# A change to a kernel

A Trainium2 kernel in raw Bass. Each change is traced through the code before it is run; then its result is given, and at the end why.

## The inputs

From the reference program:

~~~python
kernel_name = 'mk_gnn_ffn_d1_gnn_r8_ab3d14'
~~~

The reference program's inputs, by name, type and shape:

~~~text
x: float32 [12500, 256]
src: int32 [212500]
dst: int32 [212500]
L0_gnn_W: float32 [256, 256]
L0_gnn_att_src: float32 [4, 64]
L0_gnn_att_dst: float32 [4, 64]
L0_gnn_bias: float32 [256]
L0_gnn_ln_gamma: float32 [256]
L0_gnn_ln_beta: float32 [256]
L0_ffn_Wr: float32 [256, 8]
L0_ffn_br: float32 [8]
L0_ffn_W1: float32 [8, 256, 512]
L0_ffn_b1: float32 [8, 512]
L0_ffn_W2: float32 [8, 512, 256]
L0_ffn_b2: float32 [8, 256]
L0_ffn_gamma: float32 [256]
L0_ffn_beta: float32 [256]
~~~

## The kernel

This version passes the check below. Parts that the changes do not touch are left out, as marked.

~~~python
from contextlib import ExitStack
import math
import concourse.bass as bass
from concourse import mybir
F32 = mybir.dt.float32
BF16 = mybir.dt.bfloat16
I16 = mybir.dt.int16
I32 = mybir.dt.int32
U32 = mybir.dt.uint32
ALU = mybir.AluOpType
ACT = mybir.ActivationFunctionType
X = mybir.AxisListType.X
P = 128
TILES = 14
EARLY = 10
ACT_TILES = 4
CHUNK = TILES * P
GATHERS = TILES - 1
X_BATCH = 3
X_LAG = 5
X_SLOT = GATHERS // X_BATCH * X_BATCH
X_FIRST = 9
X_AHEAD = 8
WALK = 5
RING = 4
ROWS_RING = 4
PAIR_RING = 4
TOP16 = (1 << 15) - 1
NEG_SLOPE, LN_EPS, DEN_EPS = 0.2, 1e-5, 1e-16
ROOT_SEED = 1597463007.0
BIG = 1e30
CAPACITY_FACTOR = 1.25
GROUP = 512
def sure_rounds(chunks):
    return ((chunks | RING - 1) - 3) // RING
def sizes(N, E):
    chunks = -(-E // CHUNK)
    sure = sure_rounds(chunks)
    steps = chunks + N // P + 1
    steps = max(0, -(-(steps - 3 - sure * RING) // (RING * WALK))) * RING * WALK + sure * RING + 3
    blocks = -(-(N + P) // (2 * P)) * 2
    groups = -(-N // GROUP)
    return chunks, steps, blocks, groups
class At:
    def __init__(self, k, mul, off):
        self.k, self.mul, self.off = k, mul, off
    def number(self, lead=0):
        return self.k * self.mul + (self.off + lead)
    def slot(self, lead=0, ring=None):
        return (self.off + lead) % (ring or self.mul)
    def landed(self, dmas, lead=0, ring=None):
        ring = ring or self.mul
        return self.k * (16 * dmas * (self.mul // ring)) + 16 * dmas * ((self.off + lead) // ring + 1)
class Ticks:
    def __init__(self, sem, names, back):
        self.sem, self.names, self.back, self.at = sem, names.split(), back, 0
        assert len(set(self.names)) == len(self.names)
    def mark(self, name, ins):
        assert self.names[self.at % len(self.names)] == name, (name, self.names[self.at % len(self.names)])
        self.at += 1
        ins.then_inc(self.sem, 1)
    def value(self, name, at, lead=0):
        n = len(self.names)
        return at.k * (n * at.mul) + ((at.off + lead + self.back) * n + self.names.index(name) + 1)
    def wait(self, eng, name, at, lead=0):
        eng.wait_ge(self.sem, self.value(name, at, lead))
    def skip(self, eng, names, at):
        i = self.names.index(names[0])
        assert self.names[i:i + len(names)] == list(names) and self.at % len(self.names) == i
        eng.wait_ge(self.sem, self.value(names[0], at) - 1)
        eng.sem_inc(self.sem, len(names))
        self.at += len(names)
    def credit(self, eng, ahead=(), rounds=0):
        full = self.back - (rounds or bool(ahead))
        self.at = self.names.index(ahead[0]) if ahead else 0
        eng.sem_inc(self.sem, len(self.names) * full + self.at)
    def rest(self, eng, ahead, then=None):
        n, a = self.names.index(then[0]) if then else len(self.names), self.at
        assert self.names[a - len(ahead):a] == list(ahead)
        if a < n:
            eng.wait_ge(self.sem, len(self.names) * (self.back - 1) + a)
            eng.sem_inc(self.sem, n - a)
        self.at = n if then else 0
def build(nc, x, src_t, dst, W, att_src, att_dst, g_bias, g_gamma, g_beta, Wr, br, W1, b1, W2, b2,
          f_gamma, f_beta, out, N, E):
    D = x.shape[1]
    H, C = att_src.shape
    NE, _, F = W1.shape
    KD, KF = D // P, F // P
    chunks, STEPS, BLOCKS, GROUPS = sizes(N, E)
    SURE = sure_rounds(chunks)
    HC1 = H * (C + 1)
    ONE, AS, AD = HC1, HC1 + 1, HC1 + 1 + H
    TW = AD + H
    LAST_TILES = min(GATHERS, -(-(E - (chunks - 1) * CHUNK) // P))
    LAST_ROWS = min(P, E - (chunks - 1) * CHUNK - (LAST_TILES - 1) * P)
    LAST_LATE = LAST_TILES > EARLY
    R5 = 1 + H
    SR = R5 * TILES
    SHIFT, HAS = HC1, HC1 + H
    AW = HAS + 1
    SCHED, TAB_LEAD = 256, 2
    assert N + 2 * P <= TOP16
    assert STEPS + 8 <= SCHED and SR <= P and D == H * C
    QB = GROUP // P
    PAIRS = BLOCKS // 2
    PAIR = 2 * P
    LOADED = PAIRS // PAIR_RING * PAIR_RING + 3
    SCHED_AT = (3 * PAIR_RING, 9 * PAIR_RING, 11 * PAIR_RING)
    IDX_AT = range(SCHED_AT[2], SCHED_AT[2] + RING + 1)
    assert IDX_AT[-1] <= PAIRS // PAIR_RING * PAIR_RING
    assert PAIRS >= 12 * PAIR_RING and LOADED * 2 <= BLOCKS + ROWS_RING - 1
    QL = -(-(N - (GROUPS - 1) * GROUP) // P)
    XO_ROWS = (GROUPS + 1) * GROUP
    with ExitStack() as ctx:
        def sb(name, shape, dt=F32):
            return ctx.enter_context(nc.sbuf_tensor(name, shape, dt))
        def sem(name):
            return ctx.enter_context(nc.semaphore(name))
        bank = [ctx.enter_context(nc.psum_tensor(f"bank{i}", [P, 512], F32)) for i in range(8)]
        table = nc.dram_tensor("table", [BLOCKS * P, TW], F32, kind="Internal").ap()
        dst16 = nc.dram_tensor("dst16", [chunks * CHUNK], I16, kind="Internal").ap()
        x_src = nc.dram_tensor("x_src", [chunks * P, D], F32, kind="Internal").ap()
        x_mid = nc.dram_tensor("x_mid", [XO_ROWS, D], F32, kind="Internal").ap()
        xn_rows = nc.dram_tensor("xn_rows", [XO_ROWS, D], F32, kind="Internal").ap()
        xn_cols = nc.dram_tensor("xn_cols", [KD, P, XO_ROWS], F32, kind="Internal").ap()
# ... lines 127 to 151 left out
        idx = [sb(f"idx{i}", [P, TILES], I32) for i in range(RING)]
        dst_s = sb("dst_s", [SR, 2, P], I16)
        dst_b = sb("dst_b", [P, 2, CHUNK], I16)
        tab_w = sb("tab_w", [P, RING, TW])
# ... lines 156 to 164 left out
        oh_b = sb("oh_b", [P, TILES, P], BF16)
        ohT = sb("ohT", [P, 2, TILES, P + 2], BF16)
        wcur = sb("wcur", [P, 2, 2])
        node = sb("node", [P, 2])
        sel = sb("sel", [P, RING])
        newseg = sb("newseg", [SR, 2, P + 1])
        pen = sb("pen", [SR, 2, P])
        asrc = sb("asrc", [P, SR])
        runmax = sb("runmax", [SR, P])
        lastmax = sb("lastmax", [SR, P])
        last_p = sb("last_p", [P, TILES, 3, R5], BF16)
        last_r = sb("last_r", [P, TILES, R5])
        node_v = sb("node_v", [P, TILES, R5])
        nohas = sb("nohas", [P, TILES])
        mtile = sb("mtile", [P, TILES, H])
        mnode = sb("mnode", [P, H])
        zn = sb("zn", [P, H])
# ... lines 182 to 191 left out
        r_m = sb("r_m", [1, 2, H])
        r_d = sb("r_d", [1, 2 * H])
        r_f = sb("r_f", [1, 2 * H])
        r_c = sb("r_c", [1, HC1])
# ... lines 196 to 203 left out
        ln2 = sb("ln2", [P, 4])
        xn = sb("xn", [P, 2, D])
        xn_t = sb("xn_t", [P, 2, KD, P])
        turn_by = sb("turn_by", [P, RING, P + 1])
# ... lines 208 to 226 left out
        def part(flat, at, *shape):
            names = "abcd"[:len(shape)]
            assert at + math.prod(shape) <= flat.shape[1]
            return flat[:, at:at + math.prod(shape)].rearrange(
                f"p ({' '.join(names)}) -> p {' '.join(names)}", **dict(zip(names, shape)))
# ... lines 232 to 237 left out
        fxn = part(flat_msg, 2 * TILES * HC1 - 3 * QB * D, 3, QB, D)
        assert 2 * TILES * HC1 - 3 * QB * D >= max(TILES * HC1, 2 * KF * GROUP)
        slot_size, n_w = TILES * TW, 2 * KD * F
        EP = chunks * TILES
# ... lines 242 to 256 left out
        s_att = sem("s_att")
        s_aff = sem("s_aff")
        s_x = [sem(f"s_x{i}") for i in range(PAIR_RING)]
        s_tab = [sem(f"s_tab{i}") for i in range(PAIR_RING)]
        s_pad = sem("s_pad")
        s_sched = sem("s_sched")
        s_wide = sem("s_wide")
        s_narrow = sem("s_narrow")
        s_dst16 = sem("s_dst16")
        s_idx = [sem(f"s_idx{i}") for i in range(RING)]
        s_dst = [sem(f"s_dst{i}") for i in range(2)]
        s_rows = [sem(f"s_rows{i}") for i in range(RING)]
        s_win = [sem(f"s_win{i}") for i in range(RING)]
        s_xidx = sem("s_xidx")
        s_xrow = [sem(f"s_xrow{i}") for i in range(x_ring)]
        s_xsrc = [sem(f"s_xsrc{i}") for i in range(x_ring)]
        s_xrest = sem("s_xrest")
        s_xe = [sem(f"s_xe{i}") for i in range(2)]
        s_mid = sem("s_mid")
        s_xn = sem("s_xn")
        s_fwr = sem("s_fwr")
        s_fw1 = [[sem(f"s_fw1_{i}_{half}") for half in range(2)] for i in range(2)]
        s_fb1 = sem("s_fb1")
        s_fw2 = sem("s_fw2")
        s_fx = [sem(f"s_fx{i}") for i in range(3)]
        s_stored = sem("s_stored")
        s_const = sem("s_const")
        s_pool = sem("s_pool")
        s_setup = sem("s_setup")
        s_once = sem("s_once")
        s_exp = sem("s_exp")
        s_nested = sem("s_nested")
        s_granted = sem("s_granted")
        s_dve_held = sem("s_dve_held")
        s_sp_held = sem("s_sp_held")
        s_turn = sem("s_turn")
        p1_pe = Ticks(sem("p1_pe"), "T* R0 R1", 4)
        p1_dve = Ticks(sem("p1_dve"), "xT* stats* mv*", 4)
        p1_act = Ticks(sem("p1_act"), "row0 lg0 row1 lg1 ln* rstd*", 4)
        MSGS = [f"msg{i}" for i in range((TILES - ACT_TILES) // 2)]
        dve2 = Ticks(sem("dve2"), """
            EDGE_V self_z ZE self_l LE SEL* D MASK* DMIN self_d LAST_HI* LAST_R* LAST_MID* MPEN* LAST_LO* st_m msg0 mv_m msg1 msg2 msg3 r_t msg4
            wcur^ r_sc newseg^ r_mn node^ r_d1 r_d pen^ xn NODE_V* RUNMAX^ NOHAS* LASTMAX^ MTILE* ohT0^ MNODE* AD* MAXSELF* ohT^ ZN*
            accshift SHIFT* mergedshift HI* REST* MID* merged0 merged1 LO* merged2 merged3 den rden
            biased0 biased1 biased2 biased3 st xstat mv gam xvar zsum normed xmid""", 6)
        FIRST_ROW = 6
        act2 = Ticks(sem("act2"), """oh_b* we we_act carry msgs0 ln2 y2 asrc^ msgs rexp acc carried nT oh* xrow xT wself selfm ln1 y1 xln xrstd""", 6)
        pe2 = Ticks(sem("pe2"), "nodemax* agg lT^ nT xrow xT lastT^ turned^ expand* carry half", 6)
        fin = At(0, 1, 0)
        fin_dve = Ticks(sem("fin_dve"), "st_m mv_m xn", 0)
        fin_act = Ticks(sem("fin_act"), "ln2 y2 nT", 0)
        ROOT = "v vh seed sq0 t0 r0 sq1 t1 r1 sq2 t2 rstd".split()
        HID = [f"h{i}" for i in range(2 * KF)]
        dve3 = Ticks(sem("dve3"), "res b2 st2 mv2 " + " ".join(ROOT) + " gam normed out", 2)
        act3 = Ticks(sem("act3"), " ".join(HID), 2)
        pe3 = Ticks(sem("pe3"), " ".join(HID) + " out", 2)
        sp3 = Ticks(sem("sp3"), "stored", 3)
        psX = [bank[i][:, :].rearrange("p (b k n) -> p b k n", b=2, k=KD) for i in (0, 1)]
        psH = [bank[i][:, 0:D + 2 * H] for i in (2, 3, 6, 7)]
        psW = bank[4][:, 0:D + 2 * H]
        psS = bank[5]
        psT, psR, psM = bank[0][0:SR, 0:P], bank[0][:, P:P + SR], bank[0][:, P + SR:P + 4 * SR]
        psO = [bank[i][:, :].bitcast(BF16)[:, 0:TILES // 2 * P] for i in (1, 2)]
        psE = bank[3][:, 0:3 * 2 * H * TILES]
        psA = bank[4][:, 0:HC1]
        psC = bank[5][0:1, 0:AW]
        psXT = [bank[5][:, 320:320 + P], bank[6][:, 328:328 + P]]
        psXR = bank[6][:, 64:64 + D + H]
        psV = bank[6][:, 0:TILES * H].rearrange("p (t h) -> p t h", h=H)
        psN = bank[7][:, 0:KD * (P + 1)].rearrange("p (k n) -> p k n", k=KD)
        psU = [bank[i][:, :] for i in (2, 3, 4, 5)]
        psY = [bank[i][:, :].rearrange("p (q d) -> p q d", d=D) for i in (6, 7)]
        N_ATT = 3
        N_WX = N_ATT + 1
        N_LOWS = N_WX + 10
        N_DIAG = N_LOWS + 1 + 2 * 9 + 4
        N_SETUP = N_DIAG + 2
        N_MEAN = N_SETUP + 2 + 1
        N_PICKED = N_MEAN + 13
        N_EXP = [N_MEAN + 3, N_PICKED + 2, N_PICKED + 7]
        N_TOP = N_EXP[2] + 3
        N_EXPERT = N_TOP + 5
        WTOP = 9
        pads = [(r, min(P, XO_ROWS - r)) for r in range(N, XO_ROWS, P)]
        col_pads = [(r, min(D, XO_ROWS - r)) for r in range(N, XO_ROWS, D)]
        block = ctx.enter_context(nc.Block())
        def row(v):
            return v.rearrange("(a d) -> a d", a=1)
        def head_cols(ap):
            return ap.rearrange("p (h c) -> p h c", h=H)
        def over(ap, n):
            return ap.unsqueeze(len(ap.shape)).to_broadcast([*ap.shape, n])
        def hold(eng, counted, at=None):
            if at is None or not isinstance(at.k, int):
                eng.sem_inc(counted, 1)
        def four(k, step):
            for j in range(RING):
                step(At(k, RING, j + 1), -2, 5)
        def far_rounds(eng, total, step, long=False, left=0):
            end = left * RING + 3
            with eng.If(total > SURE * RING + 3):
                with eng.Fori(SURE - left, (STEPS - 3) // RING - left, WALK) as far:
                    with eng.If(far * RING + end < total):
                        with nc.Fori(far, far + WALK, engines=[eng.engine], hint_back_edge=long) as k:
                            with eng.If(k * RING + end < total):
                                four(k, step)
                        hold(eng, s_nested)
        def walk(eng, total, step, long=False, **final):
            early = eng.value_load(tot_i[0:1, 1:2], min_val=(SURE - 1) * RING + 3, max_val=STEPS - RING)
            for j in range(-4, 1):
                step(At(0, RING, j), -j, 5)
            for n in range(1, (SURE - 1) * RING + 1):
                step(At(0, RING, n), -2, 5)
            far_rounds(eng, total, step, long, left=1)
            for j in range(RING):
                step(At(early // RING, RING, j + 1), -2, 5, **(final if j == RING - 1 else {}))
        def among(lo, hi):
            return [lo <= lag <= hi for lag in (-2, -1, 0, 1, 2, 3, 4, 5)]
        def behind(total):
            return [At(total // RING, RING, j) for j in (1, 2, 3)]
        def each_pair(begin, end):
            return [At(p // PAIR_RING, PAIR_RING, p % PAIR_RING) for p in range(begin, end)]
        def pair_ahead(c):
            return (c - X_AHEAD) * PAIRS // chunks
        def stage(c):
            c = (c + x_turn * X_BATCH) % (x_ring * X_BATCH)
            return (c // X_SLOT + 1) * slot_size + c % X_SLOT * D
        def parts_of(slot):
            return [len(x_parts) - x_ring + (slot - 1) * slot_parts + j for j in range(slot_parts)]
        def x_rows_out(part):
            return (x_src.rearrange("(q i) d -> q (i d)", i=chunks)[:, part.start * D:part.stop * D],
                    flat_rows[:, bass.ds(stage(part.start), (part.stop - part.start) * D)])
        def x_taken(eng):
            for i in range(len(x_parts) - x_ring, len(x_parts)):
                eng.wait_ge(s_xrow[i % x_ring], 16 * sum(p.stop - p.start for p in x_parts[i % x_ring::x_ring]))
                hold(eng, s_nested)
        def x_left(eng, parts):
            for i in parts:
                eng.wait_ge(s_xsrc[i % x_ring], 16 * (i // x_ring + 1))
                hold(eng, s_nested)
        def rows_landed(at, lead):
            return at.landed(GATHERS, lead)
        def steps_to_run(eng):
            eng.wait_ge(s_setup, N_SETUP)
            return eng.value_load(tot_i[0:1, 0:1], min_val=SURE * RING + 3, max_val=STEPS)
        @block.sync
        def _(sp):
            sp.dma_start(wx[:, :, 0:D], W.rearrange("(k p) n -> p k n", p=P)).then_inc(s_w, 16)
            def load_pair(at, lead):
                sp.dma_start(x_in[:, at.slot(lead), :, :],
                             x[bass.ds(at.number(lead) * PAIR, PAIR), :].rearrange("(p b) d -> p b d", b=2))\
                  .then_inc(s_x[at.slot(lead)], 16)
# ... lines 409 to 418 left out
            def store_pair(at, lead):
                p1_act.wait(sp, "lg1", at, lead)
                hold(sp, s_sp_held, at)
                sp.dma_start(table[bass.ds(at.number(lead) * PAIR, PAIR), :].rearrange("(p b) c -> p b c", b=2),
                             row_out[:, at.slot(lead), :, :]).then_inc(s_tab[at.slot(lead)], 16)
            def store_x(i):
                landed = sum(p.stop - p.start for p in x_parts[i % x_ring:i + 1:x_ring])
                sp.wait_ge(s_xrow[i % x_ring], 16 * landed)
                hold(sp, s_sp_held)
                sp.dma_start(*x_rows_out(x_parts[i])).then_inc(s_xsrc[i % x_ring], 16)
            def pair(at, more, stores=True):
                if more:
                    p1_pe.wait(sp, "T*", at, -2)
                    hold(sp, s_sp_held, at)
                    p1_dve.wait(sp, "stats*", at, -2)
                    hold(sp, s_sp_held, at)
                    load_pair(at, 3)
                if stores:
                    store_pair(at, -1)
                for i, p in enumerate(x_parts):
                    if max(pair_ahead(p.stop - 1), 0) + X_LAG == at.number():
                        store_x(i)
            def pairs(begin, end):
                for at in each_pair(begin, end):
                    pair(at, True)
            held = {}
            def entry(which, at, lead, most):
                n = at.number(lead)
                if not isinstance(at.k, int):
                    return sp.value_load(step_tab[0:1, which, bass.ds(TAB_LEAD + n, 1)], min_val=0, max_val=most)
                if (which, n) not in held:
                    held[which, n] = sp.value_load(step_tab[0:1, which, TAB_LEAD + n:TAB_LEAD + n + 1], min_val=0, max_val=most)
                return held[which, n]
            def load_edges(at):
                slot = at.slot(1)
                c = entry(1, at, 5, chunks - 1)
                sp.dma_start(idx[slot][:, :], src_t[bass.ds(c * P, P), :]).then_inc(s_idx[slot], 16)
            def load_dst(slot, c):
                sp.dma_start(dst_s[:, slot, :], dst16.rearrange("(t o e) -> t o e", o=1, e=P)
                             [bass.ds(c * TILES, TILES), :, :].to_broadcast([TILES, R5, P])).then_inc(s_dst[slot], 16)
                sp.dma_start(dst_b[:, slot, :], dst16.rearrange("(a e) -> a e", e=CHUNK)
                             [bass.ds(c, 1), :].to_broadcast([P, CHUNK])).then_inc(s_dst[slot], 16)
            def load_window(at, lead):
                slot = at.slot(lead)
                w = entry(0, at, lead, N)
                sp.dma_start(tab_w[:, slot, :], table[bass.ds(w, P), :]).then_inc(s_win[slot], 16)
                sp.dma_start(x_w[:, slot, :], x[bass.ds(w, P), :]).then_inc(s_win[slot], 16)
            def store_xn(at, slot):
                w = entry(0, at, 0, N)
                sp.dma_start(xn_rows[bass.ds(w, P), :], xn[:, slot, :]).then_inc(s_xn, 16)
                sp.dma_start(xn_cols[:, :, bass.ds(w, P)].rearrange("k p n -> p k n"), xn_t[:, slot, :, :])\
                  .then_inc(s_xn, 16)
            def load_x(slot, c):
                sp.dma_start(xe[:, slot, :], x_src[bass.ds(c * P, P), :]).then_inc(s_xe[slot], 16)
            def step(at, lo, hi):
                before, prev, own, ahead, far, to_row, to_turn, to_load = among(lo, hi)
                if to_load:
                    dve2.wait(sp, "xstat", at, -1)
# ... lines 477 to 480 left out
                if ahead:
                    sp.wait_ge(s_rows[at.slot(1)], rows_landed(at, 1))
                    hold(sp, s_sp_held, at)
                    load_edges(at)
                if far:
                    dve2.wait(sp, "ohT^", at)
                    hold(sp, s_sp_held, at)
                    load_dst(at.slot(0, 2), entry(1, at, 4, chunks - 1))
# ... lines 489 to 498 left out
                if before:
                    sp.wait_ge(s_xn, at.k * (32 * RING) + 32 * (at.off + 1))
                    hold(sp, s_sp_held, at)
                    dve2.wait(sp, "xn", at)
                    hold(sp, s_sp_held, at)
                    act2.wait(sp, "nT", at)
# ... lines 505 to 557 left out
            def load_rows(at, lead, to, rows_of):
                sp.dma_start(to[:, at.slot(lead), :, :],
                             rows_of[bass.ds(at.number(lead) * GROUP, GROUP), :].rearrange("(q p) d -> p q d", p=P))\
                  .then_inc(s_fx[at.slot(lead)], 16)
            def load_cols(at, lead):
                sp.dma_start(fxT[:, at.slot(lead), :, :],
                             xn_cols[:, :, bass.ds(at.number(lead) * GROUP, GROUP)].rearrange("k p n -> p k n"))\
                  .then_inc(s_fx[at.slot(lead)], 16)
            def load_group(at, lead):
                load_cols(at, lead)
                load_rows(at, lead, fxn, xn_rows)
                load_rows(at, lead, fx, x_mid)
# ... lines 570 to 638 left out
        def _(pool):
# ... lines 640 to 649 left out
            def gather_x(c):
                i, r = divmod(c, X_BATCH)
                if r == 0 and i >= x_ring:
                    pool.wait_ge(s_xsrc[i % x_ring], 16 * (i // x_ring))
                    hold(pool, s_granted)
                if c >= X_AHEAD:
                    p1_pe.wait(pool, "T*", each_pair(pair_ahead(c), PAIRS)[0])
                pool.indirect_dma_start(flat_rows[:, bass.ds(stage(c), D)], None, x,
                                        bass.IndirectOffsetOnAxis(ap=x_idx[:, c * TILES + GATHERS:(c + 1) * TILES], axis=0),
                                        bounds_check=None, oob_is_err=False).then_inc(s_xrow[i % x_ring], 16)
# ... lines 660 to 669 left out
            def gather(at, lo, hi, repeated=False, cell=0, tiles=GATHERS):
# ... lines 671 to 690 left out
                for t in range(GATHERS):
                    if t == FIRST_ROW:
                        if not first_row:
                            pe2.wait(pool, "lT^", at, -2)
                        if repeated:
                            pool.tensor_tensor(turn[:, cell + 1:cell + 2], turn[:, 2:3], turn[:, 2:3], ALU.add).then_inc(s_turn, 1)
# ... lines 697 to 707 left out
        def _(pe):
# ... lines 709 to 713 left out
            def transpose_pair(at, lead):
                pe.wait_ge(s_x[at.slot(lead)], at.landed(1, lead))
                p1_dve.wait(pe, "xT*", at, lead - 3)
                for b in range(2):
                    for k in range(KD):
                        mm = pe.transpose(psX[(at.off + lead) % 2][:, b, k, :],
                                          x_in[:, at.slot(lead), b, k * P:(k + 1) * P], ident[:, :])
                p1_pe.mark("T*", mm)
# ... lines 722 to 728 left out
            def pair(at, more):
                if more:
                    transpose_pair(at, 1)
                else:
                    p1_pe.skip(pe, ["T*"], at)
                p1_dve.wait(pe, "xT*", at, -1)
                for b in range(2):
                    p1_act.wait(pe, ("lg0", "lg1")[b], at, -2)
                    for k in range(KD):
                        mm = pe.matmul(psH[at.off % 2 * 2 + b], xT[:, at.off % 2, b, k, :], wx[:, k, :],
                                       start=(k == 0), stop=(k == KD - 1))
                    p1_pe.mark(("R0", "R1")[b], mm)
            def pairs(begin, end):
                for at in each_pair(begin, end):
                    pair(at, True)
# ... lines 744 to 762 left out
            def step(at, lo, hi, late=True, before_carry=0):
                s, q = at.slot(0, 2), at.slot(-1, 2)
                before, prev, own, ahead, far, to_row, to_turn, to_load = among(lo, hi)
                def sums(tiles, of, lead):
                    for t in tiles:
                        if t == TILES - ACT_TILES:
                            act2.wait(pe, "msgs0", at, lead)
                        elif t == TILES - ACT_TILES // 2:
                            act2.wait(pe, "msgs", at, lead)
                        elif t % 2 == 0 and t // 2 < len(MSGS):
                            dve2.wait(pe, MSGS[t // 2], at, lead)
                        mm = pe.matmul(psA, oh[:, of, t, :], msg[:, of, t, :], start=(t == 0), stop=(t == TILES - 1))
                    return mm
# ... lines 776 to 797 left out
                if before:
                    dve2.wait(pe, "xn", at)
                    dve2.wait(pe, "zsum", at, -1)
                    for k in range(KD):
# ... lines 802 to 824 left out
                if far:
                    dve2.wait(pe, "LASTMAX^", at)
                    pe2.mark("lastT^", pe.matmul(psR, lastmax[:, :], ident[0:SR, 0:SR], start=True, stop=True))
                    dve2.wait(pe, "ohT^", at)
                    act2.wait(pe, "oh*", at)
                    for t in range(TILES):
# ... lines 831 to 887 left out
            def last_group(at, at3):
# ... lines 889 to 906 left out
                pe3.mark("out", mm)
            fin_dve.wait(pe, "xn", fin)
            dve2.wait(pe, "zsum", over_last)
            for k in range(KD):
# ... lines 911 to 917 left out
            pe.wait_ge(s_setup, N_TOP)
            pe.matmul(bank[5][:, 0:2], ones[0:1, :], rt[0:1, WTOP, 0:2], start=True, stop=True).then_inc(s_once, 1)
            pe.wait_ge(s_setup, N_TOP + 1)
            with pe.Fori(0, (GROUPS - 1) // 6) as k:
# ... lines 922 to 925 left out
        def _(act):
# ... lines 927 to 937 left out
            def pair_rstd(at, lead):
                s = at.slot(lead)
                p1_dve.wait(act, "mv*", at, lead - 1)
                p1_act.mark("ln*", act.activation(y1[:, s, :, 0], mv1[:, s, :, 1], ACT.Ln, bias=eps[:, 0:1]))
                p1_act.wait(act, "ln*", at, lead - 1)
                p1_act.mark("rstd*", act.activation(y1[:, s, :, 1], y1[:, s, :, 0], ACT.Exp, scale=-0.5))
# ... lines 944 to 964 left out
            def step(at, lo, hi, late=True, missing=0):
                s, q = at.slot(0, 2), at.slot(-1, 2)
                before, prev, own, ahead, far, to_row, to_turn, to_load = among(lo, hi)
                def copy_one_hots(to):
                    half = TILES // 2
                    for i in range(2):
                        ins = act.activation(to[:, i * half:(i + 1) * half, :],
                                             psO[i].rearrange("p (t n) -> p t n", n=P), ACT.Copy)
                    return ins
                def messages(tiles, name):
                    for t in tiles:
                        for h in range(H):
                            ins = act.activation(head_cols(msg[:, s, t, :])[:, h, :],
                                                 head_cols(rows[:, at.slot(), t, 0:HC1])[:, h, :], ACT.Copy,
                                                 scale=we[:, t, h:h + 1])
                    act2.mark(name, ins)
                middle = TILES - ACT_TILES // 2
                if ahead:
                    pe2.wait(act, "turned^", at, -1)
                    pe2.wait(act, "nodemax*", at, -1)
                    act2.mark("oh_b*", copy_one_hots(oh_b[:, :, :]))
                else:
# ... lines 987 to 1010 left out
                if far:
                    act.wait_ge(s_rows[at.slot(2)], rows_landed(at, 2) - 16 * missing)
                    act2.wait(act, "xrow", at, -1)
                    pe2.wait(act, "lT^", at, -1)
                    act2.mark("asrc^", act.activation(asrc[:, :].rearrange("p (t r) -> p t r", r=R5),
                                                      rows[:, at.slot(2), :, ONE:AD], ACT.Copy))
# ... lines 1017 to 1022 left out
                if prev:
                    dve2.wait(act, "r_d", at)
                    act2.mark("rexp", act.activation(r_f[:, :], r_d[:, :], ACT.Exp))
                    pe2.wait(act, "agg", at)
# ... lines 1027 to 1047 left out
                if to_row:
# ... lines 1049 to 1051 left out
                    act.activation(head_cols(row13[:, 0:HC1])[:, :, 0:C], head_cols(psXR[:, 0:D]), ACT.Copy,
                                   scale=xln[:, 1:2])
                    act2.mark("xrow", act.activation(row13[:, AS:AD], psXR[:, D:D + H], ACT.Copy, scale=xln[:, 1:2]))
                else:
                    act2.skip(act, ["xrow"], at)
# ... lines 1057 to 1105 left out
            def group(at, n):
                for f in range(2 * KF):
                    e, fk = divmod(f, KF)
                    pe3.wait(act, HID[f], at)
                    if f == 0:
                        pe3.wait(act, "out", at, -1)
                    act3.mark(HID[f], act.activation(hT[:, f, 0:n], psU[f % len(psU)][:, 0:n], ACT.Gelu,
                                                     bias=b1_sb[:, e, fk:fk + 1]))
# ... lines 1114 to 1119 left out
        def _(dve):
            done = [0]
            def link(ins):
                done[0] += 1
                ins.then_inc(s_setup, 1)
                dve.wait_ge(s_setup, done[0])
# ... lines 1126 to 1140 left out
            def prepare_next(p):
                prepare(At(p // PAIR_RING, PAIR_RING, p % PAIR_RING), 1)
# ... lines 1143 to 1146 left out
            dve.memset(row_out[:, :, :, :], 1.0).then_inc(s_pool, 1)
            dve.memset(newseg[:, :, :], 1.0).then_inc(s_pool, 1)
            dve.memset(acc[:, :], 1.0).then_inc(s_pool, 1)
            dve.memset(carry[:, :], 0.0).then_inc(s_pool, 1)
# ... lines 1151 to 1236 left out
            def step(at, lo, hi):
                s, q = at.slot(0, 2), at.slot(-1, 2)
                s4, q4, n4 = at.slot(), at.slot(-1), at.slot(1)
                before, prev, own, ahead, far, to_row, to_turn, to_load = among(lo, hi)
                left_out = []
                def settle():
                    if left_out:
                        dve2.skip(dve, left_out, at)
                        left_out.clear()
                def done(name):
                    if name not in left_out:
                        dve2.wait(dve, name, at)
                def mark(on, name, make):
                    if on:
                        settle()
                        dve2.mark(name, make())
                    else:
                        left_out.append(name)
                def head(ap, h):
                    return head_cols(ap)[:, h, :]
                def one_hots(half):
                    t = slice(half * TILES // 2, (half + 1) * TILES // 2)
                    return dve.tensor_scalar(ohT[:, s, t, 0:P], dst_b[:, s, :].rearrange("p (t n) -> p t n", n=P)[:, t, :],
                                             node[:, s:s + 1], None, ALU.is_equal)
                def message(name):
                    t = 2 * MSGS.index(name)
                    mark(own, name, lambda: dve.tensor_tensor(
                        msg[:, s, t:t + 2, :].rearrange("p t (h c) -> p t h c", h=H),
                        rows[:, s4, t:t + 2, 0:HC1].rearrange("p t (h c) -> p t h c", h=H),
                        over(psV[:, t:t + 2, :], C + 1), ALU.mult))
                def row_stats():
                    if to_turn:
                        dve.wait_ge(s_xe[at.slot(4, 2)], at.landed(1, 4, 2))
                    mark(to_turn, "xstat", lambda: dve.bn_stats(xst[:, :], xe[:, at.slot(4, 2), :]))
                def row_variance():
                    done("xstat")
                    hold(dve, s_dve_held, at)
                    act2.wait(dve, "xln", at, -1)
                    hold(dve, s_dve_held, at)
                    mark(to_turn, "xvar", lambda: dve.bn_aggr(xmv[:, :], xst[:, :]))
                if lo > 2:
# ... lines 1278 to 1283 left out
                    return
                r_sc, r_mn = r_m[:, 0, :], r_m[:, 1, :]
                pr, part = psR.rearrange("p (t r) -> p t r", r=R5), [last_p[:, :, i, :] for i in range(3)]
                if own:
                    pe2.wait(dve, "expand*", at, -1)
                mark(own, "EDGE_V", lambda: dve.tensor_reduce(
                    edge_v[:, :, :], psE.rearrange("p (t a r) -> p t r a", a=3, r=2 * H), X, ALU.add))
                act2.wait(dve, "wself", at, -1)
                mark(own, "self_z", lambda: dve.tensor_tensor(zs[:, :], tab_w[:, s4, AS:AD], tab_w[:, s4, AD:TW], ALU.add))
                done("EDGE_V")
                mark(own, "ZE", lambda: dve.tensor_tensor(ze[:, :, :], rows[:, s4, :, AS:AD], edge_v[:, :, 0:H], ALU.add))
                done("self_z")
                mark(own, "self_l", lambda: dve.scalar_tensor_tensor(
                    out=zs[:, :], in0=zs[:, :], scalar=NEG_SLOPE, in1=zs[:, :], op0=ALU.mult, op1=ALU.max))
                done("ZE")
                mark(own, "LE", lambda: dve.scalar_tensor_tensor(
                    out=ze[:, :, :], in0=ze[:, :, :], scalar=NEG_SLOPE, in1=ze[:, :, :], op0=ALU.mult, op1=ALU.max))
                pe2.wait(dve, "carry", at, -2)
                mark(ahead, "SEL*", lambda: dve.tensor_tensor(
                    sel[:, n4:n4 + 1], node[:, q:q + 1], wcur[:, q, 1:2], ALU.is_equal))
                done("LE")
                act2.wait(dve, "we_act", at, -1)
                mark(own, "D", lambda: dve.tensor_tensor(le[:, :, :], ze[:, :, :], edge_v[:, :, H:], ALU.subtract))
                pe2.wait(dve, "nT", at, -1)
                mark(ahead, "MASK*", lambda: dve.tensor_tensor(
                    turn_by[:, n4, P:P + 1], node[:, q:q + 1], wcur[:, q, 1:2], ALU.is_lt))
                done("D")
                mark(own, "DMIN", lambda: dve.tensor_scalar(le[:, :, :], le[:, :, :], 0.0, None, ALU.min))
# ... lines 1312 to 1314 left out
                if ahead:
                    pe2.wait(dve, "lastT^", at, -1)
                    pe2.wait(dve, "nodemax*", at, -1)
                mark(ahead, "LAST_HI*", lambda: dve.tensor_copy(part[0], pr))
                done("LAST_HI*")
                mark(ahead, "LAST_R*", lambda: dve.tensor_tensor(last_r[:, :, :], pr, part[0], ALU.subtract))
                mark(ahead, "LAST_MID*", lambda: dve.tensor_tensor(part[1], pr, part[0], ALU.subtract))
                mark(ahead, "MPEN*", lambda: dve.tensor_scalar(mpen[:, n4:n4 + 1], turn_by[:, n4, P:P + 1], BIG, -BIG, ALU.mult, ALU.add))
                done("LAST_MID*")
                mark(ahead, "LAST_LO*", lambda: dve.tensor_tensor(part[2], last_r[:, :, :], part[1], ALU.subtract))
                mark(before, "st_m", lambda: dve.bn_stats(st2[:, :], x_o[:, s, 0:D]))
                if own:
                    act2.wait(dve, "we", at)
                    pe2.wait(dve, "agg", at, -1)
                message(MSGS[0])
                done("st_m")
                hold(dve, s_dve_held, at)
                mark(before, "mv_m", lambda: dve.bn_aggr(x_o[:, s, D:D + 2], st2[:, :]))
                for name in MSGS[1:4]:
                    message(name)
                if prev:
                    act2.wait(dve, "carry", at)
                mark(prev, "r_t", lambda: dve.tensor_scalar(r_t[:, :], carry[:, HAS:HAS + 1], BIG, -BIG, ALU.mult, ALU.add))
                message(MSGS[4])
                mark(far, "wcur^", lambda: dve.tensor_copy(wcur[:, s, :], w_tab[:, bass.ds(at.number(2), 2)]))
                done("r_t")
                mark(prev, "r_sc", lambda: dve.tensor_scalar(r_sc, carry[:, SHIFT:HAS], r_t[:, 0:1], None, ALU.add))
                if far:
                    dve.wait_ge(s_dst[s], at.landed(2, 2, 2))
                mark(far, "newseg^", lambda: dve.tensor_tensor(
                    newseg[:, s, 1:P], dst_s[:, s, 1:P], dst_s[:, s, 0:P - 1], ALU.not_equal))
                done("r_sc")
                mark(prev, "r_mn", lambda: dve.tensor_tensor(r_mn, r_sc, adsh[0:1, q4, H:], ALU.max))
                done("wcur^")
                mark(far, "node^", lambda: dve.tensor_tensor(node[:, s:s + 1], iota_col[:, :], wcur[:, s, 0:1], ALU.add))
                done("r_mn")
                mark(prev, "r_d1", lambda: dve.tensor_tensor(r_d[:, 0:H], r_sc, r_mn, ALU.subtract))
                mark(prev, "r_d", lambda: dve.tensor_tensor(r_d[:, H:], adsh[0:1, q4, H:], r_mn, ALU.subtract))
                done("newseg^")
                mark(far, "pen^", lambda: dve.tensor_scalar(pen[:, s, :], newseg[:, s, 0:P], -BIG, None, ALU.mult))
                if before:
                    act2.wait(dve, "y2", at)
                    pe2.wait(dve, "nT", at, -2)
                    dve.wait_ge(s_xn, at.k * (32 * RING) + 32 * at.off)
                mark(before, "xn", lambda: dve.tensor_scalar(
                    xn[:, s, :], x_o[:, s, 0:D], x_o[:, s, D:D + 1], ln2[:, 3:4], ALU.subtract, ALU.mult))
                if ahead or far:
                    pe2.wait(dve, "lT^", at)
                mark(ahead, "NODE_V*", lambda: dve.tensor_reduce(
                    node_v[:, :, :], psM.rearrange("p (t a r) -> p t r a", a=3, r=R5), X, ALU.add))
                if far:
                    pe2.wait(dve, "lastT^", at, -1)
                done("pen^")
                mark(far, "RUNMAX^", lambda: dve.tensor_tensor_scan(runmax[:, :], pen[:, s, :], psT, -BIG, ALU.add, ALU.max))
                done("NODE_V*")
                mark(ahead, "NOHAS*", lambda: dve.tensor_scalar(nohas[:, :], node_v[:, :, 0], BIG, -BIG, ALU.mult, ALU.add))
                done("RUNMAX^")
                mark(far, "LASTMAX^", lambda: dve.tensor_tensor(lastmax[:, :], runmax[:, :], newseg[:, s, 1:P + 1], ALU.mult))
                done("NOHAS*")
                mark(ahead, "MTILE*", lambda: dve.tensor_tensor(
                    mtile[:, :, :], node_v[:, :, 1:R5], over(nohas[:, :], H), ALU.add))
                if far:
                    pe2.wait(dve, "expand*", at, -1)
                    pe2.wait(dve, "turned^", at, -2)
                    done("node^")
                mark(far, "ohT0^", lambda: one_hots(0))
                done("MTILE*")
                mark(ahead, "MNODE*", lambda: dve.tensor_reduce(
                    mnode[:, :], mtile[:, :, :].rearrange("p t h -> p h t"), X, ALU.max))
                if ahead:
                    dve.wait_ge(s_win[n4], at.landed(2, 1))
                mark(ahead, "AD*", lambda: dve.tensor_copy(adsh[:, n4, 0:H], tab_w[:, n4, AD:TW]))
                done("MNODE*")
                mark(ahead, "MAXSELF*", lambda: dve.tensor_tensor(mnode[:, :], mnode[:, :], tab_w[:, n4, AS:AD], ALU.max))
                mark(far, "ohT^", lambda: one_hots(1))
                done("MAXSELF*")
                mark(ahead, "ZN*", lambda: dve.tensor_tensor(zn[:, :], mnode[:, :], tab_w[:, n4, AD:TW], ALU.add))
                if prev:
                    act2.wait(dve, "acc", at)
                mark(prev, "accshift", lambda: dve.tensor_copy(acc[:, SHIFT:HAS], adsh[:, q4, H:]))
                done("ZN*")
                mark(ahead, "SHIFT*", lambda: dve.scalar_tensor_tensor(
                    out=adsh[:, n4, H:], in0=zn[:, :], scalar=NEG_SLOPE, in1=zn[:, :], op0=ALU.mult, op1=ALU.max))
                done("accshift")
                mark(prev, "mergedshift", lambda: dve.tensor_copy(acc[0:1, SHIFT:HAS], r_mn))
                done("SHIFT*")
                mark(ahead, "HI*", lambda: dve.tensor_copy(adsh_p[:, 0, :], adsh[:, n4, :]))
                done("HI*")
                mark(ahead, "REST*", lambda: dve.tensor_tensor(adsh_r[:, :], adsh[:, n4, :], adsh_p[:, 0, :], ALU.subtract))
                mark(ahead, "MID*", lambda: dve.tensor_tensor(adsh_p[:, 1, :], adsh[:, n4, :], adsh_p[:, 0, :], ALU.subtract))
                def merged(h):
                    first_row = head(acc[0:1, 0:HC1], h)
                    mark(prev, f"merged{h}", lambda: dve.scalar_tensor_tensor(
                        out=first_row, in0=first_row, scalar=r_f[:, H + h:H + h + 1], in1=head(r_c[:, :], h),
                        op0=ALU.mult, op1=ALU.add))
                if prev:
                    act2.wait(dve, "carried", at)
                merged(0)
                merged(1)
                done("MID*")
                mark(ahead, "LO*", lambda: dve.tensor_tensor(adsh_p[:, 2, :], adsh_r[:, :], adsh_p[:, 1, :], ALU.subtract))
                merged(2)
                merged(3)
                done("merged3")
                mark(prev, "den", lambda: dve.tensor_scalar(rden[:, :], head_cols(acc[:, 0:HC1])[:, :, C], DEN_EPS, None, ALU.add))
                done("den")
                mark(prev, "rden", lambda: dve.reciprocal(rden[:, :], rden[:, :]))
                done("rden")
                def biased(h):
                    c = slice(h * C, (h + 1) * C)
                    mark(prev, f"biased{h}", lambda: dve.scalar_tensor_tensor(
                        out=o[:, c], in0=head(acc[:, 0:HC1], h)[:, 0:C], scalar=rden[:, h:h + 1], in1=g_aff[:, 0, c],
                        op0=ALU.mult, op1=ALU.add))
# ... lines 1428 to 1449 left out
                mark(prev, "xmid", lambda: dve.scalar_tensor_tensor(
                    out=x_o[:, q, 0:D], in0=o[:, :], scalar=0.0, in1=x_w[:, q4, :], op0=ALU.max, op1=ALU.add))
                settle()
            walk(dve, total, step, long=True)
# ... lines 1454 to 1456 left out
            def moments_of(at, lead, names, rows_of, n_q):
                for q in range(n_q):
                    ins = dve.bn_stats(fst[:, q, :], rows_of(q))
                dve3.mark(names[0], ins)
                dve3.wait(dve, names[0], at, lead)
                hold(dve, s_dve_held, at)
                for q in range(n_q):
                    ins = dve.bn_aggr(fmv[:, q, :], fst[:, q, :])
                dve3.mark(names[1], ins)
                dve3.wait(dve, names[1], at, lead)
            def root_of(at, lead, names):
                def own(name):
                    dve3.wait(dve, name, at, lead)
# ... lines 1470 to 1486 left out
                def own(name):
                    dve3.wait(dve, name, at)
# ... lines 1489 to 1519 left out
            pe2.wait(dve, "nT", over_last, -1)
            fin_dve.mark("xn", dve.tensor_scalar(xn[:, 0, :], x_o[:, 0, 0:D], x_o[:, 0, D:D + 1], ln2[:, 3:4],
                                                 ALU.subtract, ALU.mult))
            dve.wait_ge(s_once, 4)
            link(dve.tensor_tensor(zcol[:, :], zcol[:, :], psN[:, :, P], ALU.add))
            assert done[0] == N_MEAN
            dve.wait_ge(s_once, 5)
            link(dve.scalar_tensor_tensor(out=rt[:, 1, :], in0=bank[4][0:1, 0:NE], scalar=1.0 / N, in1=rt[:, 0, :],
                                          op0=ALU.mult, op1=ALU.add))
            exps = [0]
            def softmax(src, to):
                link(dve.tensor_reduce(rt[:, 15, 0:1], rt[:, src, :], X, ALU.max))
                link(dve.tensor_scalar(rt[:, 14, :], rt[:, src, :], rt[:, 15, 0:1], None, ALU.subtract))
                assert done[0] == N_EXP[exps[0]]
                exps[0] += 1
                dve.wait_ge(s_exp, exps[0])
                link(dve.tensor_reduce(rt[:, 15, 1:2], rt[:, 13, :], X, ALU.add))
                link(dve.reciprocal(rt[:, 15, 2:3], rt[:, 15, 1:2]))
                link(dve.tensor_scalar(rt[:, to, :], rt[:, 13, :], rt[:, 15, 2:3], None, ALU.mult))
            softmax(1, 2)
            capacity = float(math.ceil(N * CAPACITY_FACTOR / NE))
            link(dve.tensor_scalar(rt[:, 3, :], rt[:, 2, :], float(N), 1e-30, ALU.mult, ALU.max))
            link(dve.reciprocal(rt[:, 4, :], rt[:, 3, :]))
            link(dve.tensor_scalar(rt[:, 5, :], rt[:, 4, :], capacity, 1.0, ALU.mult, ALU.min))
            link(dve.tensor_tensor(rt[:, 6, :], rt[:, 5, :], rt[:, 2, :], ALU.mult))
            link(dve.max(rt[:, 8, :], rt[:, 6, :]))
            link(dve.max_index(top_i[:, :], rt[:, 8, :], rt[:, 6, :]))
            link(dve.tensor_copy(top_ii[:, :], top_i[:, :]))
            assert done[0] == N_PICKED
            softmax(6, 7)
            link(dve.max(rt[:, 8, :], rt[:, 7, :]))
            link(dve.tensor_scalar(rt[:, 14, :], rt[:, 8, :], rt[:, 8, 0:1], None, ALU.subtract))
            assert done[0] == N_EXP[exps[0]]
# ... lines 1553 to 1557 left out
            dve.wait_ge(s_once, 6)
            link(dve.tensor_copy(wtop[:, :], bank[5][:, 0:2]))
            dve.wait_ge(s_fw2, 64)
            for i in range(2):
# ... lines 1562 to 1571 left out
def kernel(**inputs):
# ... lines 1573 to 1575 left out
    N, E = inputs["x"].shape[0], inputs["src"].shape[0]
# ... lines 1577 to 1585 left out
    def tiles(a):
        return _np.ascontiguousarray(a.reshape(chunks, TILES, P).transpose(0, 2, 1)).reshape(chunks * P, TILES)
    arrays = {"x_rows": rows, "src_tiles": tiles(src), "dst": dst}
    arrays.update((k, host[k]) for k in _WEIGHTS)
    nc = _bacc.Bacc("TRN2", target_bir_lowering=False, num_devices=1)
    args = [nc.dram_tensor(f"in_{k}", a.shape, mybir.dt.from_np(a.dtype), kind="ExternalInput").ap()
            for k, a in arrays.items()]
    args.append(nc.dram_tensor("out_0", (N, rows.shape[1]), F32, kind="ExternalOutput").ap())
# ... lines 1594 to 1596 left out
PAD_NODE = 1 << 20
_WEIGHTS = ["L0_gnn_W", "L0_gnn_att_src", "L0_gnn_att_dst", "L0_gnn_bias", "L0_gnn_ln_gamma", "L0_gnn_ln_beta",
# ... lines 1599 to 1601 left out
~~~

## The check

Each version is built for the chip and then run in the instruction-level simulator with its race detector on. The run must end, and the outputs must be finite and agree with the reference within bounds. A version can fail by a data race, a semaphore race, a deadlock, NaN or inf, wrong values, a read of memory that it has not written, or a refusal by the build. The simulator fills memory that was never written with NaN and refuses most reads of bytes that still belong to an earlier tile. The race detector takes semaphore waits and drains, with what follows from them, as order. Queue order serves between TensorE's matmuls and transposes, except in the row-tile case below; on another engine it does not order a compute instruction's write after an earlier compute instruction's read, whatever the distance. It also counts as data races, when nothing orders them, two engines on one PSUM bank and 32-partition quadrant, reads included; two matmuls from different row tiles of one tiling mode into one bank and quadrant; and two Pool instructions in which different Q7 cores both read or both write the same 16 partitions, the cores being counted from each operand's start partition. A wait on an engine's compute instruction covers its earlier compute instructions. Most reads of SBUF or PSUM bytes last written under another tensor's name are refused, padding included.

## Change 1, to the kernel above

~~~diff
--- before.py
+++ after.py
@@ -296,7 +296,7 @@
         MSGS = [f"msg{i}" for i in range((TILES - ACT_TILES) // 2)]
         dve2 = Ticks(sem("dve2"), """
             EDGE_V self_z ZE self_l LE SEL* D MASK* DMIN self_d LAST_HI* LAST_R* LAST_MID* MPEN* LAST_LO* st_m msg0 mv_m msg1 msg2 msg3 r_t msg4
-            wcur^ r_sc newseg^ r_mn node^ r_d1 r_d pen^ xn NODE_V* RUNMAX^ NOHAS* LASTMAX^ MTILE* ohT0^ MNODE* AD* MAXSELF* ohT^ ZN*
+            wcur^ r_sc newseg^ r_mn node^ r_d1 r_d pen^ xn NODE_V* ohT0^ NOHAS* RUNMAX^ MTILE* LASTMAX^ MNODE* AD* MAXSELF* ohT^ ZN*
             accshift SHIFT* mergedshift HI* REST* MID* merged0 merged1 LO* merged2 merged3 den rden
             biased0 biased1 biased2 biased3 st xstat mv gam xvar zsum normed xmid""", 6)
         FIRST_ROW = 6
@@ -1358,26 +1358,27 @@
                     dve.wait_ge(s_xn, at.k * (32 * RING) + 32 * at.off)
                 mark(before, "xn", lambda: dve.tensor_scalar(
                     xn[:, s, :], x_o[:, s, 0:D], x_o[:, s, D:D + 1], ln2[:, 3:4], ALU.subtract, ALU.mult))
-                if ahead or far:
-                    pe2.wait(dve, "lT^", at)
+                if ahead:
+                    pe2.wait(dve, "nodemax*", at)
                 mark(ahead, "NODE_V*", lambda: dve.tensor_reduce(
                     node_v[:, :, :], psM.rearrange("p (t a r) -> p t r a", a=3, r=R5), X, ALU.add))
-                if far:
-                    pe2.wait(dve, "lastT^", at, -1)
-                done("pen^")
-                mark(far, "RUNMAX^", lambda: dve.tensor_tensor_scan(runmax[:, :], pen[:, s, :], psT, -BIG, ALU.add, ALU.max))
-                done("NODE_V*")
-                mark(ahead, "NOHAS*", lambda: dve.tensor_scalar(nohas[:, :], node_v[:, :, 0], BIG, -BIG, ALU.mult, ALU.add))
-                done("RUNMAX^")
-                mark(far, "LASTMAX^", lambda: dve.tensor_tensor(lastmax[:, :], runmax[:, :], newseg[:, s, 1:P + 1], ALU.mult))
-                done("NOHAS*")
-                mark(ahead, "MTILE*", lambda: dve.tensor_tensor(
-                    mtile[:, :, :], node_v[:, :, 1:R5], over(nohas[:, :], H), ALU.add))
                 if far:
                     pe2.wait(dve, "expand*", at, -1)
                     pe2.wait(dve, "turned^", at, -2)
                     done("node^")
                 mark(far, "ohT0^", lambda: one_hots(0))
+                done("NODE_V*")
+                mark(ahead, "NOHAS*", lambda: dve.tensor_scalar(nohas[:, :], node_v[:, :, 0], BIG, -BIG, ALU.mult, ALU.add))
+                if far:
+                    pe2.wait(dve, "lT^", at)
+                    pe2.wait(dve, "lastT^", at, -1)
+                done("pen^")
+                mark(far, "RUNMAX^", lambda: dve.tensor_tensor_scan(runmax[:, :], pen[:, s, :], psT, -BIG, ALU.add, ALU.max))
+                done("NOHAS*")
+                mark(ahead, "MTILE*", lambda: dve.tensor_tensor(
+                    mtile[:, :, :], node_v[:, :, 1:R5], over(nohas[:, :], H), ALU.add))
+                done("RUNMAX^")
+                mark(far, "LASTMAX^", lambda: dve.tensor_tensor(lastmax[:, :], runmax[:, :], newseg[:, s, 1:P + 1], ALU.mult))
                 done("MTILE*")
                 mark(ahead, "MNODE*", lambda: dve.tensor_reduce(
                     mnode[:, :], mtile[:, :, :].rearrange("p t h -> p h t"), X, ALU.max))
~~~

### Trace

1. The diff, in order.
 - `dve2` names: `ohT0^` moves up to follow `NODE_V*`; `RUNMAX^` moves behind `NOHAS*`, `LASTMAX^` behind `MTILE*`. The count of names is unchanged.
 - The wait before `NODE_V*`, `if ahead or far: pe2.wait(dve, "lT^", at)`, becomes `if ahead: pe2.wait(dve, "nodemax*", at)`. It touches psM, bank 0.
 - `RUNMAX^`, with its `lastT^` wait, moves down and gets its own `lT^` wait. It touches psT, pen, runmax.
 - `NOHAS*`, `MTILE*` and `LASTMAX^` are interleaved anew.
 - `ohT0^`, with its `expand*` and `turned^` waits and `done("node^")`, moves up. It touches ohT slot s.

2. Does mark order match the names? The code marks NODE_V*, ohT0^, NOHAS*, RUNMAX^, MTILE*, LASTMAX^, MNODE*; the string lists exactly that. `Ticks.mark` asserts nothing false.

3. Do skipped names work? In the walk, j=-2 gives lo=2: far true, ahead false. NODE_V* goes to `left_out`; marking ohT0^ calls `settle`, which waits for the preceding value and adds 1. Then `done("NODE_V*")` waits for a value already granted. NOHAS* is settled at RUNMAX^, MTILE* at LASTMAX^. With far false and ahead true, ohT0^ is settled at NOHAS*, RUNMAX^ at MTILE*, and LASTMAX^ at MNODE*. The runs are contiguous, so `skip` holds.

4. Can the moved waits form a cycle? ohT0^ now needs `expand*` of at-1 and `turned^` of at-2 before RUNMAX^ of at. Both names belong to earlier steps of PE, and the later RUNMAX^ of at is not needed for them: in the earlier code LASTMAX^ of at-1 was already past. `lastT^` for this step waits for `LASTMAX^` of this step, which is still marked. No cycle shows.

5. Data of the moved instructions. ohT0^ reads `node[:, s]` after `done("node^")` and dst_b after the `s_dst` wait before newseg^. RUNMAX^ keeps `done("pen^")`, `lT^` and `lastT^`. LASTMAX^ keeps `done("RUNMAX^")`; MTILE* keeps `done("NOHAS*")`. NOHAS* reads node_v after `done("NODE_V*")`. Old readers of ohT slot s are covered by the two kept PE waits, as far as printed lines show; operands stay as they were, so legality is unchanged.

6. What does NODE_V* share with PE? `psT, psR, psM = bank[0][0:SR, 0:P], bank[0][:, P:P + SR], bank[0][:, P + SR:P + 4 * SR]`. With H=4 (merged0 to merged3), R5=5 and SR=70: psT takes columns 0-127 on partitions 0-69, psM columns 198-407 on 128 partitions. All lie in bank 0, and psT shares quadrants 0, 1 and 2 with psM. pe2 is "nodemax* agg lT^ ...": after nodemax* PE does agg, then the instruction that carries lT^, whose product RUNMAX^ reads as psT.

7. Is lT^ of the same step ordered against NODE_V* now? Lines 776 to 797 of the PE step are left out, so its waits are not visible. Yet the passing code had NODE_V* wait for lT^ of the same step, so lT^ there came before NODE_V*. No PE or ACT line changed. A path NODE_V*(at) to lT^(at) would have closed a cycle in the old version; the renumbering only exchanges names that come after NODE_V*, so it creates no such path.

8. Does some other wait on DVE still put lT^ first? Waits before NODE_V* in the step: pe2 `expand*`, `carry`, `nT`, `lastT^`, `nodemax*`, `agg` with lead -1 or -2; act2 `we`, `carry`, `y2` of at. In act2, y2 precedes `asrc^`, the SBUF source for the transpose. s_dst and s_xn come from SP loads and stores of other steps. The new `nodemax*` value of at is two below lT^. Nothing printed covers lT^(at).

9. First trips. j=-2: no NODE_V*. j=-1 (lo=1): ahead and far are both true; NODE_V* may start at nodemax*, and the lT^ transpose may write bank 0 at that time. The middle steps are the same, and there agg lies between the two on PE but is not tied to the DVE read. In the last steps far is off and no transpose follows. So the pair stands from j=-1 on.

10. Does the PSUM rule apply to disjoint columns? The Trainium skill's PSUM page says that two engines on one bank and 32-partition quadrant collide even at disjoint columns, and asks for semaphore guarding by bank × quadrant. The check counts that as a data race, reads included.

11. Weighing: naming, skips, cycles and moved data close. The unordered PE write to psT against the DVE read of psM in bank 0 stands in every step with ahead and far. psM's own values are complete after nodemax*, so wrong values are not the first sign. The forecast is a data race through a PSUM bank conflict.

Verdict before the run: it fails with a data race (chance of passing: 5 in 100).

### Result

The version failed with a data race.

~~~text
PsumBankConflict: PSUM bank conflict (core 0): PE WRITE(bank0) and the earlier DVE READ(bank0) both use PSUM bank 0, partitions 0-31, and nothing orders them: the earlier instruction is DVE instruction #327 and engine PE is only synchronized with DVE instructions through #322.
Prior Instruction I-41324 : DVE TensorReduce out=[dt.float32@node_v_set:[[70, 128], [1, 70]]] in=[dt.float32@bank0_set+198:[[512, 128], [15, 14], [1, 5], [5, 3]]] op=AluOpType.add axis=AxisListType.X  update:S[dve2]++1
Current Instruction I-17152 :  PE Matmult wait:S[act2]>=118 out=[dt.float32@bank0_set:[[512, 70], [1, 128]]] in=[dt.float32@ident_set:[[128, 128], [1, 128]], dt.float32@asrc_set:[[70, 128], [1, 70]]] start_tensor_calc=True stop_tensor_calc=True tile_size=(128, 128) tile_position=(0, 0)  update:S[pe2]++1
~~~

## Trying a fix

Steps 7, 9 and 10 found this fault. DVE #327 is `NODE_V*`, reading psM from column 198; the PE transpose writes psT in bank 0. Its act2 wait, 118 = 5 * 22 + 8, is `asrc^` of j=-1. PE knows DVE only through #322. The `lT^` wait must precede `NODE_V*` again.

~~~diff
--- before.py
+++ after.py
@@ -1359,6 +1359,6 @@
                 mark(before, "xn", lambda: dve.tensor_scalar(
                     xn[:, s, :], x_o[:, s, 0:D], x_o[:, s, D:D + 1], ln2[:, 3:4], ALU.subtract, ALU.mult))
-                if ahead:
-                    pe2.wait(dve, "nodemax*", at)
+                if ahead or far:
+                    pe2.wait(dve, "lT^", at)
                 mark(ahead, "NODE_V*", lambda: dve.tensor_reduce(
                     node_v[:, :, :], psM.rearrange("p (t a r) -> p t r a", a=3, r=R5), X, ALU.add))
~~~

The PE write to psT now completes before DVE reads psM, as in the passing kernel, and `lT^` also covers the earlier `nodemax*`. The moved `ohT0^` and the interleaved names stay, and the later `lT^` wait is merely redundant. No count changes. The remaining risk is a left-out wait on `ohT0^` that relied on its old place after `RUNMAX^` and `LASTMAX^`; the printed waits show none, so passing is likely. Chance of passing: 90 in 100.

The patched version passed the check.

The run confirms the restored order: the patch cures the conflict, though the patched version was not run on a chip. It gives up part of the change, since `NODE_V*` and `ohT0^` again wait behind `lT^`; the new interleaving stays. "must precede `NODE_V*` again" is too strong: any order between the pair, or psT and psM in different banks, would do. That no left-out wait relied on the old place of `ohT0^` was a guess; the pass bears it out.

## Why change 1 failed

The deciding rule is exclusion by bank × 32-partition quadrant, stated by the check and by the Trainium skill's PSUM page; disjoint columns do not help. Before the change, `pe2.wait(dve, "lT^", at)` ahead of `NODE_V*` put the psT write before the psM read.

A chip would be harmed when the accesses overlap: that page gives `PSUM_COLLISION`, status 1004, and wrong data for colliding reads.

The trace in hindsight. The forecast was right. Steps 6, 8 and 9 decided it: shared bank 0, no remaining wait that covers `lT^` of the same step, and the pair standing "from j=-1 on", which the message confirms for j=-1.

Step 3 has one false count: `settle` "adds 1" at `ohT0^` for j=-2. There `before` is false too, so `xn` and `NODE_V*` are both left out after `pen^`, and `skip` adds 2. The run of names stays contiguous, so its conclusion stands. Step 8's list of waits leaves out the printed act2 waits `wself` and `we_act` of at-1; neither covers `lT^` of at, so its conclusion stands too.

Step 7 could not see PE lines 776 to 797, and step 8 could not see DVE lines 1312 to 1314. The message settles both doubts, since nothing orders the pair. It also settles step 10, since disjoint columns were refused.

To carry over. When a wait before a PSUM access is narrowed to the instruction that produces the data, check which other engines' accesses the old wait also held apart from it, by bank and 32-partition quadrant rather than by columns.
